# A change to a kernel

A Trainium2 kernel in raw Bass. Each change is traced through the code before it is run; then its result is given, and at the end why.

## The inputs

From the reference program:

~~~python
kernel_name = 'mk_gnn_ffn_d2_gnn_r8_8d4dd6'
~~~

The reference program's inputs, by name, type and shape:

~~~text
x: float32 [6250, 256]
src: int32 [206250]
dst: int32 [206250]
edge_attr_3: float32 [206250, 3]
L0_gnn_W: float32 [256, 256]
L0_gnn_a_src: float32 [8, 32]
L0_gnn_a_dst: float32 [8, 32]
L0_gnn_edge_W: float32 [256, 3]
L0_gnn_edge_b: float32 [256]
L0_gnn_bias: float32 [256]
L0_ffn_Wr: float32 [256, 8]
L0_ffn_br: float32 [8]
L0_ffn_ln_g: float32 [8, 256]
L0_ffn_ln_b: float32 [8, 256]
L0_ffn_W1: float32 [8, 256, 1024]
L0_ffn_b1: float32 [8, 1024]
L0_ffn_W2: float32 [8, 1024, 256]
L0_ffn_b2: float32 [8, 256]
L1_gnn_W: float32 [256, 256]
L1_gnn_attn_l: float32 [1, 8, 32]
L1_gnn_attn_r: float32 [1, 8, 32]
L1_gnn_bias: float32 [256]
L1_ffn_gate_w: float32 [256, 8]
L1_ffn_gate_b: float32 [8]
L1_ffn_w1: float32 [8, 256, 1024]
L1_ffn_b1: float32 [8, 1024]
L1_ffn_w2: float32 [8, 1024, 256]
L1_ffn_b2: float32 [8, 256]
~~~

## The kernel

This version passes the check below. Parts that the changes do not touch are left out, as marked.

~~~python
from contextlib import ExitStack
import numpy as np
import concourse.bass as bass
from concourse import mybir
F32 = mybir.dt.float32
BF16 = mybir.dt.bfloat16
I32 = mybir.dt.int32
ALU = mybir.AluOpType
ACT = mybir.ActivationFunctionType
AX_X = mybir.AxisListType.X
P = 128
N, D, E = 6250, 256, 206250
HEADS, DH = 8, 32
NT = -(-N // P)
# ... lines 15 to 24 left out
NR = P * EC // RB
CH = 4
CK = P
# ... lines 28 to 40 left out
EPS = 1e-5
ROW = D + HEADS
PAIRS = 9
K_ENC = PAIRS * 4
def semaphores(nc, ctx, prefix):
    taken = []
    def retire():
        nc.clear_and_free_semaphores(taken)
        nc.all_engine_barrier()
    def sem(name):
        taken.append(nc.alloc_semaphore(prefix + name))
        return taken[-1]
    ctx.callback(retire)
    return sem
# ... lines 55 to 59 left out
        sb = lambda n, s, d: ctx.enter_context(nc.sbuf_tensor("pl_" + n, s, d))
        ps = lambda n, s: ctx.enter_context(nc.psum_tensor("pl_" + n, s, F32))
        sem = semaphores(nc, ctx, "pl_")
# ... lines 63 to 74 left out
        ident = sb("ident", [P, P], F32)
# ... lines 76 to 109 left out
        s_in, s_attr, s_pad, s_const, s_pe, s_tab = (sem(n) for n in ("in", "attr", "pad", "const", "pe", "tab"))
        s_out, s_row, s_wq, s_bt, s_rix, s_zp = (sem(n) for n in ("out", "row", "wq", "bt", "rix", "zp"))
        s_pass, s_split, s_rest, s_bl, s_grid = (sem(n) for n in ("pass", "split", "rest", "bl", "grid"))
        s_win, s_go, s_cp, s_step, s_chain, s_tile = (sem(n) for n in ("win", "go", "cp", "step", "chain", "tile"))
# ... lines 114 to 117 left out
        block = ctx.enter_context(nc.Block())
# ... lines 119 to 199 left out
        def _(act):
            act.wait_ge(s_attr, 32)
            nc.scalar.copy(part[:, 0, :, :], attr[:, :, :].rearrange("p e c -> p c e")).then_inc(s_split, 1)
            for i in range(1, 3):
                act.wait_ge(s_rest, i)
                nc.scalar.copy(part[:, i, :, :], rest[:, :, :]).then_inc(s_split, 1)
            act.wait_ge(s_pad, 7)
            act.wait_ge(s_split, 3)
            for i in range(3):
                for c in range(3):
                    act.dma_start(dr["attrp"][4 * i + c, 0:P * EC].rearrange("(p e) -> p e", p=P), part[:, i, c, :]).then_inc(s_tab, 16)
                act.dma_start(dr["attrp"][4 * i + 3, 0:P * EC].rearrange("(p e) -> p e", p=P),
                              ones[:, 0 if i == 0 else 1, :]).then_inc(s_tab, 16)
            act.dma_start(dr["attrp"][:, P * EC:EP], tail_b[:, :]).then_inc(s_tab, 16)
# ... lines 214 to 251 left out
            def done(ins):
                steps[0] += 1
                ins.then_inc(s_chain, 1)
                v.wait_ge(s_chain, steps[0])
# ... lines 256 to 379 left out
def node_phase(nc, io, dr, layer):
    first = layer == 0
    with ExitStack() as ctx:
        sb = lambda n, s, d: ctx.enter_context(nc.sbuf_tensor(f"n{layer}_" + n, s, d))
        ps = lambda n, s: ctx.enter_context(nc.psum_tensor(f"n{layer}_" + n, s, F32))
        sem = semaphores(nc, ctx, f"n{layer}_")
        U = 7
        xs = sb("xs", [P, NT, D], F32)
        st = sb("st", [P, NT, 6], F32)
        mean = sb("mean", [P, NT], F32)
        var = sb("var", [P, NT], F32)
        dif = sb("dif", [P, NT], F32)
        std = sb("std", [P, NT], F32)
        rstd = sb("rstd", [P, NT], F32)
        w_in = sb("w_in", [P, 2, D], F32)
        w = sb("w", [P, 2, D], F32)
        avec = sb("avec", [P, 2, 2], F32)
        amask = sb("amask", [P, 2, HEADS], F32)
        amat = sb("amat", [P, 2, 2 * HEADS], F32)
        ident = sb("ident", [P, P], F32)
        ncol = sb("ncol", [P, NT], F32)
        eps = sb("eps", [P, 1], F32)
        xg = sb("xg", [P, U, D], F32)
        xt = sb("xt", [P, U, 2, P], F32)
        ht = sb("ht", [P, U, P, 2], F32)
        row = sb("row", [P, U, ROW], F32)
        wcol = sb("wcol", [P, U, HEADS, 2], F32)
        ps_x = ps("ps_x", [P, 2, 512])
        ps_h = ps("ps_h", [P, 2, 512])
        ps_t = ps("ps_t", [P, 2, 512])
        ps_a = ps("ps_a", [P, 2, 512])
        s_x = [sem(f"x{c}") for c in range(U)]
        s_w, s_const, s_zero, s_stat, s_var, s_std, s_xn, s_chain = (sem(n) for n in ("w", "const", "zero", "stat", "var", "std", "xn", "chain"))
        s_wt, s_wts, s_amat, s_xt, s_xts, s_h, s_hts, s_hrow, s_a, s_acp, s_pass, s_passp, s_xg, s_pa = (
            sem(n) for n in ("wt", "wts", "amat", "xt", "xts", "h", "hts", "hrow", "a", "acp", "pass", "passp", "xg", "pa"))
        s_st = [sem(f"st{k}") for k in range(U)]
# ... lines 416 to 419 left out
        block = ctx.enter_context(nc.Block())
        @block.sync
        def _(sp):
            sp.dma_start(w_in[:, :, :], io["L0_gnn_W" if first else "L1_gnn_W"].rearrange("(k p) n -> p k n", p=P)).then_inc(s_w, 16)
            with nc.allow_non_contiguous_dma(reason="attention vectors as columns, once"):
                for i, name in enumerate(a_names):
                    v = io[name] if first else io[name][0]
                    sp.dma_start(avec[:, :, i], v.rearrange("(k g) d -> (g d) k", k=2)).then_inc(s_w, 16)
            for c in range(U):
                if first and c == U - 1:
                    sp.wait_ge(s_zero, 1)
                    full = (NT - 1) - c * U
                    sp.dma_start(xs[:, c * U:NT - 1, :], io["x"][c * U * P:(NT - 1) * P, :].rearrange("(t p) d -> p t d", p=P)).then_inc(s_x[c], 16)
                    sp.dma_start(xs[0:N - (NT - 1) * P, NT - 1, :], io["x"][(NT - 1) * P:N, :]).then_inc(s_x[c], 16)
                else:
                    src = io["x"] if first else dr["x2"]
                    sp.dma_start(xs[:, c * U:(c + 1) * U, :],
                                 src[c * U * P:(c + 1) * U * P, :].rearrange("(t p) d -> p t d", p=P)).then_inc(s_x[c], 16)
            for k in range(U):
                sp.sem_inc(s_st[k], 16)
            with sp.Fori(0, NT // U) as i:
                for k in range(U):
# ... lines 442 to 444 left out
                    sp.dma_start(dr["table"][bass.ds(n0, P), :], row[:, k, :]).then_inc(s_st[k], 16)
                    sp.dma_start(dr["wcol"][bass.ds(n0, P), :], wcol[:, k, :, :].rearrange("p h c -> p (h c)")).then_inc(s_st[k], 16)
                    if first:
                        hold(sp, s_hts, i * U + (k + 3), s_pass)
                        sp.dma_start(dr["hT"][:, bass.ds(n0 * 2, 2 * P)], ht[:, k, :, :].rearrange("p n c -> p (n c)")).then_inc(s_st[k], 16)
            for k in range(U):
                sp.wait_ge(s_st[k], n_st * (NT // U) + 16)
        @block.gpsimd
        def _(pool):
            nc.gpsimd.memset(ident[:, :], 0.0).then_inc(s_const, 1)
            nc.gpsimd.memset(amask[:, :, :], 1.0).then_inc(s_const, 1)
            pool.wait_ge(s_const, 2)
            nc.gpsimd.affine_select(out=ident[:, :], in_=ident[:, :], compare_op=ALU.not_equal, fill=1.0, base=0,
                                    pattern=[[-1, P]], channel_multiplier=1).then_inc(s_const, 1)
            nc.gpsimd.affine_select(out=amask[:, :, :], in_=amask[:, :, :], compare_op=ALU.is_ge, fill=0.0, base=0,
                                    pattern=[[P, 2], [-DH, HEADS]], channel_multiplier=1).then_inc(s_const, 1)
            pool.wait_ge(s_const, 4)
            nc.gpsimd.affine_select(out=amask[:, :, :], in_=amask[:, :, :], compare_op=ALU.is_ge, fill=0.0, base=DH - 1,
                                    pattern=[[-P, 2], [DH, HEADS]], channel_multiplier=-1).then_inc(s_const, 1)
            nc.gpsimd.iota(ncol[:, :], pattern=[[P, NT]], base=0, channel_multiplier=1,
                           allow_small_or_imprecise_dtypes=True).then_inc(s_const, 1)
        @block.tensor
        def _(pe):
            pe.wait_ge(s_const, 6)
            pe.wait_ge(s_w, 48)
            if first:
                for o in range(2):
                    for i in range(2):
                        mm = nc.tensor.transpose(ps_x[:, i, o * P:(o + 1) * P], w_in[:, o, i * P:(i + 1) * P], ident[:, :])
                mm.then_inc(s_wt, 1)
            pe.wait_ge(s_wts, 1)
            pe.wait_ge(s_amat, 1)
            def turn(i, k):
                hold(pe, s_xg, i * U + (k + 1), s_passp)
                hold(pe, s_xts, left(i, k), s_passp)
                for c in range(2):
                    mm = nc.tensor.transpose(ps_x[:, slot(k), c * P:(c + 1) * P], xg[:, k, c * P:(c + 1) * P], ident[:, :])
                mm.then_inc(s_xt, 1)
            def project(i, k):
                hold(pe, s_xts, i * U + (k + 3), s_passp)
                hold(pe, s_hrow, left(i, k), s_passp)
                hold(pe, s_hts, left(i, k), s_passp)
                for c in range(2):
                    nc.tensor.matmul(ps_h[:, slot(k), 0:D], xt[:, k, c, :], w[:, c, :], start=(c == 0), stop=(c == 1))
                for o in range(2):
                    for c in range(2):
                        mm = nc.tensor.matmul(ps_t[:, slot(k), o * P:(o + 1) * P], w[:, c, o * P:(o + 1) * P], xt[:, k, c, :],
                                              start=(c == 0), stop=(c == 1))
                mm.then_inc(s_h, 1)
            def logits(i, k):
                hold(pe, s_hts, i * U + (k + 3), s_passp)
                hold(pe, s_acp, left(i, k), s_passp)
                for o in range(2):
                    mm = nc.tensor.matmul(ps_a[:, slot(k), 0:2 * HEADS], ht[:, k, :, o], amat[:, o, :], start=(o == 0), stop=(o == 1))
                mm.then_inc(s_a, 1)
            with pe.Fori(0, NT // U) as i:
                turn(i, 0)
                turn(i, 1)
                for k in range(U):
                    project(i, k)
                    if k + 2 < U:
                        turn(i, k + 2)
# ... lines 507 to 509 left out
        @block.scalar
        def _(act):
            if first:
                act.wait_ge(s_wt, 1)
                nc.scalar.copy(w[:, :, :], ps_x[:, 0:2, 0:D]).then_inc(s_wts, 1)
            else:
                act.wait_ge(s_w, 48)
                nc.scalar.copy(w[:, :, :], w_in[:, :, :]).then_inc(s_wts, 1)
            act.wait_ge(s_var, 1)
            nc.scalar.activation(std[:, :], var[:, :], ACT.Sqrt, bias=eps[:, 0:1]).then_inc(s_std, 1)
            act.wait_ge(s_wts, 1)
            act.sem_inc(s_xts, 2)
            act.sem_inc(s_hrow, 2)
            def copy_x(i, k):
                hold(act, s_xt, i * U + (k + 1), s_pa)
                nc.scalar.copy(xt[:, k, :, :], ps_x[:, slot(k), 0:D].rearrange("p (c n) -> p c n", c=2)).then_inc(s_xts, 1)
            def copy_h(i, k):
                hold(act, s_h, i * U + (k + 1), s_pa)
                hold(act, s_st[k], i * n_st + 16, s_pa)
                nc.scalar.copy(row[:, k, 0:D], ps_h[:, slot(k), 0:D]).then_inc(s_hrow, 1)
            with act.Fori(0, NT // U) as i:
                copy_x(i, 0)
                copy_x(i, 1)
                for k in range(U):
                    if k + 2 < U:
                        copy_x(i, k + 2)
                    copy_h(i, k)
        @block.vector
        def _(v):
            steps = [0]
            def done(ins):
                steps[0] += 1
                ins.then_inc(s_chain, 1)
                v.wait_ge(s_chain, steps[0])
            done(nc.vector.memset(eps[:, :], EPS))
            if first:
                nc.vector.memset(xs[:, NT - 1, :], 0.0).then_inc(s_zero, 1)
            v.wait_ge(s_const, 6)
            v.wait_ge(s_w, 48)
            for k in range(2):
                for i in range(2):
                    done(nc.vector.tensor_scalar(amat[:, k, i * HEADS:(i + 1) * HEADS], amask[:, k, :], avec[:, k, i:i + 1], None, ALU.mult))
            v.sem_inc(s_amat, 1)
            for c in range(U):
                v.wait_ge(s_x[c], 32 if first and c == U - 1 else 16)
                for t in range(c * U, (c + 1) * U):
                    nc.vector.bn_stats(st[:, t, :], xs[:, t, :]).then_inc(s_stat, 1)
            v.wait_ge(s_stat, NT)
            done(nc.vector.tensor_tensor(mean[:, :], st[:, :, 1], st[:, :, 4], ALU.add))
            done(nc.vector.tensor_scalar(mean[:, :], mean[:, :], 0.5, None, ALU.mult))
            done(nc.vector.tensor_tensor(dif[:, :], st[:, :, 1], st[:, :, 4], ALU.subtract))
            done(nc.vector.scalar_tensor_tensor(dif[:, :], dif[:, :], 0.25, dif[:, :], ALU.mult, ALU.mult))
            done(nc.vector.tensor_tensor(var[:, :], st[:, :, 2], st[:, :, 5], ALU.add))
            done(nc.vector.scalar_tensor_tensor(var[:, :], var[:, :], 1.0 / D, dif[:, :], ALU.mult, ALU.add))
            v.sem_inc(s_var, 1)
            v.wait_ge(s_std, 1)
            done(nc.vector.reciprocal(rstd[:, :], std[:, :]))
            v.sem_inc(s_hts, 2)
            v.sem_inc(s_acp, 2)
            def normalise(i, k):
                t = i * U + k
                nc.vector.tensor_scalar(xg[:, k, :], xs[:, bass.ds(t, 1), :], mean[:, bass.ds(t, 1)], rstd[:, bass.ds(t, 1)],
                                        ALU.subtract, ALU.mult).then_inc(s_xg, 1)
            def copy_ht(i, k):
                hold(v, s_h, i * U + (k + 1), s_pass)
                hold(v, s_st[k], i * n_st + 16, s_pass)
                nc.vector.tensor_copy(ht[:, k, :, :], ps_t[:, slot(k), 0:D].rearrange("p (c n) -> p n c", c=2)).then_inc(s_hts, 1)
            def copy_a(i, k):
                hold(v, s_a, i * U + (k + 1), s_pass)
                nc.vector.tensor_copy(wcol[:, k, :, 0], ncol[:, bass.ds(i * U + k, 1)].to_broadcast([P, HEADS]))
                nc.vector.tensor_copy(wcol[:, k, :, 1], ps_a[:, slot(k), HEADS:2 * HEADS])
                nc.vector.tensor_copy(row[:, k, D:ROW], ps_a[:, slot(k), 0:HEADS]).then_inc(s_acp, 1)
            with v.Fori(0, NT // U) as i:
                for k in range(U):
                    normalise(i, k)
                for k in range(U):
                    copy_ht(i, k)
# ... lines 587 to 592 stand in the diff
        sb = lambda n, s, d: ctx.enter_context(nc.sbuf_tensor(f"e{layer}_" + n, s, d))
        ps = lambda n, s: ctx.enter_context(nc.psum_tensor(f"e{layer}_" + n, s, F32))
        sem = semaphores(nc, ctx, f"e{layer}_")
        ident = sb("ident", [P, P], F32)
        hmask = sb("hmask", [P, 2, HEADS], F32)
        own_i = sb("own_i", [P, HEADS], I32)
        prow_i = sb("prow_i", [P, 1], I32)
        own = sb("own", [P, HEADS], F32)
        prow = sb("prow", [P, 1], F32)
        dstb = sb("dstb", [P, UN, BE], I32)
        idx = sb("idx", [P, UN, CH], I32)
        wc = sb("wc", [P, UN, 2], F32)
        nf = sb("nf", [P, UN], F32)
        htw = sb("htw", [P, UN, WIN, 2], F32)
        at = sb("at", [K_ENC, UN, BE], BF16)
        rows = sb("rows", [P, UN, CH, ROW], F32)
        arep = sb("arep", [P, 2, CH, WIN, HEADS], F32)
        encr = sb("encr", [P, 2, 2, BE], F32)
        bd = sb("bd", [P, 2, 2, P], F32)
        mask = sb("mask", [P, 2, BE], F32)
        x = sb("x", [P, BE], F32)
        z = sb("z", [P, BE], F32)
        lk = sb("lk", [P, 2, BE], F32)
        prob = sb("prob", [P, 2, BE], F32)
        pt = sb("pt", [P, 2, CH * P], F32)
        mx = sb("mx", [P, 4], F32)
        nmo = sb("nmo", [P, UN], F32)
# ... lines 620 to 623 left out
        dia = sb("dia", [P, HEADS, DH], F32)
        dg = sb("dg", [P, DH], F32)
        acc = sb("acc", [P, DH], F32)
        res = sb("res", [P, UN, DH], F32)
# ... lines 628 to 634 left out
        ps_e = ps("ps_e", [P, 2, 512])
        ps_s = ps("ps_s", [P, 2, 512])
        ps_t = ps("ps_t", [P, 2, 512])
        ps_o = ps("ps_o", [P, 2, 512])
        s_nb, s_const, s_w, s_wp, s_we, s_init = (sem(n) for n in ("nb", "const", "w", "wp", "we", "init"))
        s_load = [sem(f"load{k}") for k in range(UN)]
        s_rows = [sem(f"rows{k}") for k in range(UN)]
        s_enc, s_relu, s_bd, s_s, s_a, s_lk, s_exp, s_t, s_pt, s_o, s_fin, s_out = (
            sem(n) for n in ("enc", "relu", "bd", "s", "a", "lk", "exp", "t", "pt", "o", "fin", "out"))
        s_rep, s_tab0 = sem("rep"), sem("tabf")
        s_nf, s_tab = ([sem(f"{n}{k}") for k in range(2)] for n in ("nf", "tab"))
        s_v, s_pv, s_pp, s_pa, s_ps, s_pg = (sem(n) for n in ("v", "pv", "pp", "pa", "ps", "pg"))
# ... lines 647 to 651 left out
        block = ctx.enter_context(nc.Block())
        @block.sync
        def _(sp):
            sp.dma_start(nbi[0:1, :], dr["nblk"][:, :]).then_inc(s_nb, 16)
            if first:
                with nc.allow_non_contiguous_dma(reason="a 256 x 3 matrix transposed, once"):
                    sp.dma_start(w_st[0:3, :], io["L0_gnn_edge_W"].rearrange("o c -> c o")).then_inc(s_w, 16)
                sp.dma_start(w_st[3:4, :], io["L0_gnn_edge_b"].rearrange("(a o) -> a o", a=1)).then_inc(s_w, 16)
# ... lines 660 to 671 left out
            def entry(pair):
# ... lines 673 to 675 left out
                return [nc.s_assert_within(w, 0, N, skip_runtime_bounds_check_because=why) if c % 2 == 0 else w for c, w in enumerate(vals)]
            def load(k, n, e):
                with nc.allow_non_contiguous_dma(reason="a chunk holds consecutive edges, one to a partition"):
                    sp.dma_start(idx[0:CK, k, :], dr["srcp"][bass.ds(e, BE)].rearrange("(j p) -> p j", j=CH)).then_inc(s_load[k], 16)
                sp.dma_start(dstb[:, k, :], dr["dstp"][bass.ds(e, BE)].partition_broadcast(P)).then_inc(s_load[k], 16)
                sp.dma_start(wc[:, k, :], dr["wcol"][bass.ds(n, WIN), :].rearrange("t (h c) -> (t h) c", c=2)).then_inc(s_load[k], 16)
                if first:
                    sp.dma_start(at[:, k, :], dr["attrp"][:, bass.ds(e, BE)].unsqueeze(0).to_broadcast([3, PARTS, BE])).then_inc(s_load[k], 16)
                    sp.dma_start(htw[:, k, :, :].rearrange("p t c -> p (t c)"), dr["hT"][:, bass.ds(n * 2, 2 * WIN)]).then_inc(s_load[k], 16)
            def store(b, k, n):
                hold(sp, s_out, b * 16 + 16 * UN, s_ps)
                hold(sp, s_fin, b + 3, s_ps)
                sp.dma_start(dr["agg"][bass.ds(n, WIN), :].rearrange("t (h c) -> (t h) c", c=DH), res[:, k, :]).then_inc(s_out, 16)
# ... lines 689 to 701 left out
            sp.sem_inc(s_out, 16 * UN)
            steps = steps_of(sp)
# ... lines 704 to 726 left out
        def _(pool):
            nc.gpsimd.memset(ident[:, :], 0.0).then_inc(s_const, 1)
            nc.gpsimd.memset(hmask[:, :, :], 1.0).then_inc(s_const, 1)
            pool.wait_ge(s_const, 2)
            nc.gpsimd.affine_select(out=ident[:, :], in_=ident[:, :], compare_op=ALU.not_equal, fill=1.0, base=0,
                                    pattern=[[-1, P]], channel_multiplier=1).then_inc(s_const, 1)
            nc.gpsimd.affine_select(out=hmask[:, :, :], in_=hmask[:, :, :], compare_op=ALU.is_ge, fill=0.0, base=0,
                                    pattern=[[P, 2], [-DH, HEADS]], channel_multiplier=1).then_inc(s_const, 1)
            pool.wait_ge(s_const, 4)
            nc.gpsimd.affine_select(out=hmask[:, :, :], in_=hmask[:, :, :], compare_op=ALU.is_ge, fill=0.0, base=DH - 1,
                                    pattern=[[-P, 2], [DH, HEADS]], channel_multiplier=-1).then_inc(s_const, 1)
            nc.gpsimd.iota(prow_i[:, :], pattern=[[0, 1]], base=0, channel_multiplier=1).then_inc(s_const, 1)
            nc.gpsimd.iota(own_i[:, :], pattern=[[1, HEADS]], base=0, channel_multiplier=0).then_inc(s_const, 1)
# ... lines 740 to 749 left out
            steps = steps_of(pool)
# ... lines 751 to 757 left out
        def _(pe):
# ... lines 759 to 761 left out
            pe.sem_inc(s_o, 1)
# ... lines 763 to 768 left out
            def score(b, p):
# ... lines 770 to 777 left out
                for j in range(CH):
                    mm = nc.tensor.matmul(ps_s[:, p, j * CK:(j + 1) * CK], arep[0:CK, p, j, :, :].rearrange("p t h -> p (t h)"),
                                          ident[0:CK, 0:CK], start=not first, stop=True, skip_group_check=True)
                mm.then_inc(s_s, 1)
            def turn(b, p):
                hold(pe, s_exp, b + 1, s_pp)
                hold(pe, s_pt, b + 1, s_pp)
                for j in range(CH):
                    mm = nc.tensor.transpose(ps_t[:, p, j * P:(j + 1) * P], prob[:, p, j * CK:(j + 1) * CK], ident[:, :])
                mm.then_inc(s_t, 1)
# ... lines 788 to 991 left out
TB = 256
SUB = TB // P
EXP, FF = 8, 1024
FC = FF // P
DC = D // P
CAP = -(-(5 * N) // (4 * EXP))
R = 7
XW = D + 2
# ... lines 1000 to 1002 left out
def ffn_phases(nc, io, dr, layer, src, rows_in, out):
# ... lines 1004 to 1012 left out
    with ExitStack() as outer:
# ... lines 1014 to 1016 left out
        with ExitStack() as ctx:
# ... lines 1018 to 1021 left out
            bias = sb("bias", [P, D], F32)
            xs = sb("xs", [P, NT, D], F32)
            xt = sb("xt", [P, NT, XW], F32)
            slot_i = sb("slot_i", [P, 2, NT], I32)
            wgt = sb("wgt", [P, 2, NT], F32)
            st = sb("st", [P, NT, 6], F32)
            lnv = sb("lnv", [P, 5, NT], F32)
            eps = sb("eps", [P, 1], F32)
            ident = sb("ident", [P, P], F32)
# ... lines 1031 to 1034 left out
            xg = sb("xg", [P, R, D], F32)
# ... lines 1036 to 1052 left out
            ps_x = ps("ps_x", [P, 3, 512])
# ... lines 1054 to 1060 left out
                sem(n) for n in ("xg", "t", "xT", "l", "lg", "pick", "cnt", "slot", "sc", "pp", "pa", "pv", "soft", "exp", "in"))
# ... lines 1062 to 1129 left out
            def _(pe):
                pe.wait_ge(s_const, 8)
                pe.wait_ge(s_w, 48)
                def turn(i, k):
                    hold(pe, s_xg, i * R + (k + 1), s_pp)
                    hold(pe, s_xT, i * R + (k + 1), s_pp)
                    for c in range(DC):
                        mm = nc.tensor.transpose(ps_x[:, pslot(k), c * P:(c + 1) * P], xg[:, k, c * P:(c + 1) * P], ident[:, :])
                    mm.then_inc(s_t, 1)
                def logits(i, k):
                    hold(pe, s_xT, i * R + (k + 3), s_pp)
                    for c in range(DC):
                        mm = nc.tensor.matmul(ps_l[:, bass.ds(i * R + k, 1), :], xT[:, k, c, :], wr[:, c, :], start=(c == 0), stop=(c == DC - 1))
                    mm.then_inc(s_l, 1)
                with pe.Fori(0, NT // R) as i:
                    turn(i, 0)
                    turn(i, 1)
                    for k in range(R):
                        if k + 2 < R:
                            turn(i, k + 2)
                        logits(i, k)
                pe.wait_ge(s_pick, 1)
                picks = pick[:, :, :].rearrange("p t e -> p (t e)")
                nc.tensor.matmul(ps_c[:, 0, 0:NT * EXP], upper[:, :], picks, start=True, stop=True)
                nc.tensor.matmul(ps_c[:, 1, 0:NT * EXP], allone[:, :], picks, start=True, stop=True).then_inc(s_cnt, 1)
            @block.scalar
            def _(act):
                act.wait_ge(s_var, 1)
                nc.scalar.activation(lnv[:, 3, :], lnv[:, 1, :], ACT.Sqrt, bias=eps[:, 0:1]).then_inc(s_std, 1)
                if first:
                    act.wait_ge(s_var, 2)
                    nc.scalar.activation(lnv[:, 3, :], lnv[:, 1, :], ACT.Sqrt, bias=eps[:, 0:1]).then_inc(s_std, 1)
                act.sem_inc(s_xT, 2)
                with act.Fori(0, NT // R) as i:
                    for k in range(R):
                        hold(act, s_t, i * R + (k + R + 1), s_pa)
                        nc.scalar.copy(xT[:, k, :, :], ps_x[:, pslot(k), 0:D].rearrange("p (c n) -> p c n", c=DC)).then_inc(s_xT, 1)
                act.wait_ge(s_soft, 1)
                nc.scalar.activation(pr[:, :, :], tmp[:, :, :], ACT.Exp).then_inc(s_exp, 1)
            @block.vector
            def _(v):
                steps = [0]
                def done(ins):
                    steps[0] += 1
                    ins.then_inc(s_chain, 1)
                    v.wait_ge(s_chain, steps[0])
# ... lines 1176 to 1304 left out
                if first:
                    for c in range(R):
                        v.wait_ge(s_top[c], 16 * R)
                        nc.vector.tensor_copy(xt[:, c * R:(c + 1) * R, D + 1], wgt[:, 1, c * R:(c + 1) * R]).then_inc(s_w1, 1)
        with ExitStack() as ctx:
            sb = lambda n, s, d: ctx.enter_context(nc.sbuf_tensor(f"x{layer}_" + n, s, d))
            ps = lambda n, s: ctx.enter_context(nc.psum_tensor(f"x{layer}_" + n, s, F32))
            sem = semaphores(nc, ctx, f"x{layer}_")
            ident = sb("ident", [P, P], F32)
# ... lines 1314 to 1324 left out
            wt = sb("wt", [P, 2, SUB], F32)
# ... lines 1326 to 1330 left out
            ps_x = ps("ps_x", [P, DC, TB])
            ps_h = ps("ps_h", [P, 4, 512])
            ps_y = ps("ps_y", [P, SUB, 512])
            s_const, s_t, s_xT, s_h, s_act, s_y, s_yc, s_pp, s_pa, s_pv, s_ps = (
                sem(n) for n in ("const", "t", "xT", "h", "act", "y", "yc", "pp", "pa", "pv", "ps"))
            s_ldx = [sem(f"ldx{k}") for k in range(2)]
            s_ldw = [sem(f"ldw{k}") for k in range(2)]
            s_sc = [sem(f"sc{k}") for k in range(2)]
            s_gx = [sem(f"gx{k}") for k in range(2)]
            s_ix, s_add, s_mul, s_fl, s_pq, s_free = (sem(n) for n in ("ix", "add", "mul", "fl", "pq", "free"))
# ... lines 1341 to 1343 left out
            block = ctx.enter_context(nc.Block())
            @block.sync
            def _(sp):
                def load(b, k):
                    e = sp.value_load(tab_i[0:1, bass.ds(b, 1)], min_val=0, max_val=EXP - 1)
                    one = lambda name: io[name][bass.ds(e, 1)]
                    sp.dma_start(xin[:, k, :, :], xb[bass.ds(b * TB, TB), :].rearrange("(s p) d -> p s d", p=P)).then_inc(s_ldx[k], 16)
                    if first:
                        sp.dma_start(lng[:, k, :], one("L0_ffn_ln_g").rearrange("a (p c) -> (a p) c", c=DC)).then_inc(s_ldx[k], 16)
                        sp.dma_start(lnb[:, k, :], one("L0_ffn_ln_b").rearrange("a (p c) -> (a p) c", c=DC)).then_inc(s_ldx[k], 16)
                    sp.dma_start(w1[:, k, :, :], one(names["w1"]).rearrange("a (p c) f -> (a p) c f", c=DC)).then_inc(s_ldw[k], 16)
                    sp.dma_start(w2[:, k, :, :], one(names["w2"]).rearrange("a (p j) d -> (a p) j d", j=FC)).then_inc(s_ldw[k], 16)
                    sp.dma_start(b1[:, k, :], one(names["b1"]).rearrange("a (p j) -> (a p) j", j=FC)).then_inc(s_ldw[k], 16)
                    sp.dma_start(b2[:, k, :], one(names["b2"]).rearrange("a d -> (a d)").partition_broadcast(P)).then_inc(s_ldw[k], 16)
                for k in range(2):
                    load(k, k)
                pairs = sp.value_load(cnt_i[0:1, 0:1], min_val=1, max_val=(nblk_max + 1) // 2)
                with sp.Fori(0, pairs) as i:
                    for k in range(2):
                        hold(sp, s_yc, i * 2 + (k + 2), s_ps)
                        load(i * 2 + (k + 2), k)
                for k in range(2):
                    hold(sp, s_ldx[k], pairs * n_ldx + n_ldx, s_ps)
                    hold(sp, s_ldw[k], pairs * n_ldw + n_ldw, s_ps)
            @block.gpsimd
            def _(pool):
                nc.gpsimd.memset(ident[:, :], 0.0).then_inc(s_const, 1)
                pool.wait_ge(s_const, 1)
                nc.gpsimd.affine_select(out=ident[:, :], in_=ident[:, :], compare_op=ALU.not_equal, fill=1.0, base=0,
                                        pattern=[[-1, P]], channel_multiplier=1).then_inc(s_const, 1)
                nc.gpsimd.iota(spare[:, :], pattern=[[P, SUB]], base=NP + 1, channel_multiplier=1,
                               allow_small_or_imprecise_dtypes=True).then_inc(s_const, 1)
                pool.sem_inc(s_free, 2)
                pairs = pool.value_load(cnt_i[0:1, 0:1], min_val=1, max_val=(nblk_max + 1) // 2)
                with pool.Fori(0, pairs) as i:
                    for k in range(2):
# ... lines 1380 to 1393 left out
                        pool.sem_inc(s_free, 1)
            @block.tensor
            def _(pe):
                pe.wait_ge(s_const, 2)
                def turn(k):
                    for c in range(DC):
                        for s in range(SUB):
                            mm = nc.tensor.transpose(ps_x[:, c, s * P:(s + 1) * P],
                                                     xin[:, k, s, 0:D].rearrange("p (m c) -> p c m", c=DC)[:, c, :], ident[:, :])
                    mm.then_inc(s_t, 1)
                pe.wait_ge(s_ldx[0], n_ldx)
                turn(0)
                pairs = pe.value_load(cnt_i[0:1, 0:1], min_val=1, max_val=(nblk_max + 1) // 2)
                with pe.Fori(0, pairs) as i:
                    for k in range(2):
                        hold(pe, s_ldw[k], i * n_ldw + n_ldw, s_pp)
                        hold(pe, s_xT, i * 2 + (k + 1), s_pp)
                        for j in range(FC):
                            hold(pe, s_act, i * (2 * FC) + (k * FC + j + 1), s_pp)
                            for c in range(DC):
                                mm = nc.tensor.matmul(ps_h[:, j % 4, 0:TB],
                                                      w1[:, k, c, :].rearrange("p (m j) -> p j m", j=FC)[:, j, :],
                                                      xT[:, k, c, :], start=(c == 0), stop=(c == DC - 1))
                            mm.then_inc(s_h, 1)
                        hold(pe, s_ldx[1 - k], (i + k) * n_ldx + n_ldx, s_pp)
                        turn(1 - k)
                        hold(pe, s_yc, i * 2 + (k + 1), s_pp)
                        for j in range(FC):
                            hold(pe, s_act, i * (2 * FC) + (k * FC + j + 5), s_pp)
                            for s in range(SUB):
                                mm = nc.tensor.matmul(ps_y[:, s, 0:D], hT[:, k, j, s * P:(s + 1) * P], w2[:, k, j, :],
                                                      start=(j == 0), stop=(j == FC - 1))
                        mm.then_inc(s_y, 1)
            @block.scalar
            def _(act):
                act.sem_inc(s_act, 4)
                pairs = act.value_load(cnt_i[0:1, 0:1], min_val=1, max_val=(nblk_max + 1) // 2)
                with act.Fori(0, pairs) as i:
                    for k in range(2):
                        for j in range(FC):
                            hold(act, s_h, i * (2 * FC) + (k * FC + j + 1), s_pa)
                            nc.scalar.activation(hT[:, k, j, :], ps_h[:, j % 4, 0:TB], ACT.Gelu if first else ACT.Relu,
                                                 bias=b1[:, k, j:j + 1]).then_inc(s_act, 1)
            @block.vector
            def _(v):
                def affine(k):
                    for c in range(DC):
                        if first:
                            ins = nc.vector.tensor_scalar(xT[:, k, c, :], ps_x[:, c, :], lng[:, k, c:c + 1], lnb[:, k, c:c + 1],
                                                          ALU.mult, ALU.add)
                        else:
                            ins = nc.vector.tensor_copy(xT[:, k, c, :], ps_x[:, c, :])
                    ins.then_inc(s_xT, 1)
                def rows_of(k, noted):
# ... lines 1448 to 1451 left out
                    nc.vector.tensor_copy(wt[:, k, :], xin[:, k, :, D + 1]).then_inc(s_ix, 1)
                    nc.vector.tensor_copy(idx[:, k, :], idf[:, 1, :]).then_inc(s_ix, 1)
                for n, value in enumerate((0.0, 10000.0, -10000.0)):
                    nc.vector.memset(bound[:, n, :], value).then_inc(s_fl, 1)
                v.wait_ge(s_fl, 3)
                v.sem_inc(s_yc, 1)
# ... lines 1458 to 1462 left out
                with v.Fori(0, pairs) as i:
                    for k in range(2):
# ... lines 1465 to 1468 left out
                        for s in range(SUB):
                            ins = nc.vector.tensor_tensor(y[:, k, s, :], ps_y[:, s, 0:D], b2[:, k, :], ALU.add)
                        ins.then_inc(s_yc, 1)
                        hold(v, s_yc, i * 2 + (k + 2), s_pv)
                        hold(v, s_ix, i * 8 + (4 * k + 4), s_pv)
                        if first:
                            for s in range(SUB):
                                ins = nc.vector.tensor_scalar(y[:, k, s, :], y[:, k, s, :], wt[:, k, s:s + 1], None, ALU.mult)
                            ins.then_inc(s_add, 1)
                        else:
                            for s in range(SUB):
                                ins = nc.vector.tensor_scalar(y[:, k, s, :], y[:, k, s, :], wt[:, k, s:s + 1], None, ALU.mult)
                            ins.then_inc(s_mul, 1)
                            hold(v, s_mul, i * 2 + (k + 1), s_pv)
                            part = y[:, k, :, :]
                            nc.vector.tensor_tensor(flag[:, 0, :, :], part, part, ALU.not_equal)
                            nc.vector.tensor_scalar(flag[:, 1, :, :], part, FMAX, None, ALU.is_gt)
                            nc.vector.tensor_scalar(flag[:, 2, :, :], part, -FMAX, None, ALU.is_lt).then_inc(s_fl, 1)
                            for n in range(3):
                                hold(v, s_fl, i * 8 + (4 * k + n + 4), s_pv)
                                nc.vector.copy_predicated(part, flag[:, n, :, :],
                                                          bound[:, n, :].unsqueeze(1).to_broadcast([P, SUB, D])).then_inc(s_fl, 1)
                            hold(v, s_fl, i * 8 + (4 * k + 7), s_pv)
                            hold(v, s_gx[k], i * n_sc + n_sc, s_pv)
                            nc.vector.tensor_tensor(part, part, xr[:, k, :, :], ALU.add).then_inc(s_add, 1)
                        hold(v, s_free, i * 2 + (k + 2), s_pv)
                        rows_of(1 - k, i * 8 + (4 * k + 4))
def scratch(nc):
    dr = {}
    for name, shape, dt in (("pmax", [P * EC], F32), ("smin", [P * EC], F32), ("win", [WT * P, 3], F32), ("nblk", [1, 4], I32),
                            ("dstp", [EP], I32), ("srcp", [EP], I32), ("attrp", [PARTS, EP], BF16),
                            ("blk", [MAXB, 2], I32), ("blkf", [MAXB, 1], F32),
                            ("table", [NP, ROW], F32), ("wcol", [NP, 2 * HEADS], F32), ("hT", [P, 2 * NP], F32),
                            ("agg", [NP, D], F32), ("x2", [NP + TB, D], F32), ("x3", [NP + TB, D], F32),
                            ("xb", [(max_blocks(2) + 4) * TB + 2 * P, XW], F32)):
        dr[name] = nc.dram_tensor("sc_" + name, shape, dt).ap()
    return dr
def build(nc, io, out):
    dr = scratch(nc)
    plan_phase(nc, io, dr)
# ... lines 1509 to 1515 stand in the diff
        "L0_gnn_bias", "L0_ffn_Wr", "L0_ffn_br", "L0_ffn_ln_g", "L0_ffn_ln_b", "L0_ffn_W1", "L0_ffn_b1", "L0_ffn_W2",
        "L0_ffn_b2", "L1_gnn_W", "L1_gnn_attn_l", "L1_gnn_attn_r", "L1_gnn_bias", "L1_ffn_gate_w", "L1_ffn_gate_b",
        "L1_ffn_w1", "L1_ffn_b1", "L1_ffn_w2", "L1_ffn_b2"]
def kernel(**inputs):
    import concourse.bacc as _bacc
    from concourse.bass_utils import run_bass_kernel_spmd as _run
    nc = _bacc.Bacc("TRN2", target_bir_lowering=False, num_devices=1)
    arrays, io = {}, {}
    for name in _INS:
        a = np.ascontiguousarray(inputs[name])
        arrays[f"in_{name}_dram"] = a
        io[name] = nc.dram_tensor(f"in_{name}_dram", a.shape, mybir.dt.from_np(a.dtype), kind="ExternalInput").ap()
    out = nc.dram_tensor("out_0_dram", (N, D), F32, kind="ExternalOutput").ap()
    build(nc, io, out)
    r = _run(nc, [arrays], core_ids=[0])
    return r.results[0]["out_0_dram"]
~~~

## The check

Each version is built for the chip and then run in the instruction-level simulator with its race detector on. The run must end, and the outputs must be finite and agree with the reference within bounds. A version can fail by a data race, a semaphore race, a deadlock, NaN or inf, wrong values, a read of memory that it has not written, or a refusal by the build. The simulator fills memory that was never written with NaN and refuses most reads of bytes that still belong to an earlier tile.

## Change 1, to the kernel above

~~~diff
--- before.py
+++ after.py
@@ -587,6 +587,176 @@
                     if k:
                         copy_a(i, k - 1)
                 copy_a(i, U - 1)
+def node_second(nc, io, dr):
+    with ExitStack() as ctx:
+        sb = lambda n, s, d: ctx.enter_context(nc.sbuf_tensor("n1_" + n, s, d))
+        ps = lambda n, s: ctx.enter_context(nc.psum_tensor("n1_" + n, s, F32))
+        sem = semaphores(nc, ctx, "n1_")
+        U = 7
+        A = 2 * HEADS
+        xs = sb("xs", [P, NT, D], F32)
+        st = sb("st", [P, NT, 6], F32)
+        mean = sb("mean", [P, NT], F32)
+        var = sb("var", [P, NT], F32)
+        dif = sb("dif", [P, NT], F32)
+        std = sb("std", [P, NT], F32)
+        rstd = sb("rstd", [P, NT], F32)
+        w_in = sb("w_in", [P, 2, D], F32)
+        wT = sb("wT", [P, 2, D], F32)
+        w = sb("w", [P, 2, D + A], F32)
+        avec = sb("avec", [P, 2, 2], F32)
+        amask = sb("amask", [P, 2, HEADS], F32)
+        amat = sb("amat", [P, 2, A], F32)
+        ident = sb("ident", [P, P], F32)
+        ncol = sb("ncol", [P, NT], F32)
+        eps = sb("eps", [P, 1], F32)
+        xg = sb("xg", [P, U, D], F32)
+        xt = sb("xt", [P, U, 2, P], F32)
+        row = sb("row", [P, U, ROW], F32)
+        wcol = sb("wcol", [P, U, HEADS, 2], F32)
+        ps_x = ps("ps_x", [P, 2, 512])
+        ps_h = ps("ps_h", [P, 2, 512])
+        ps_w = ps("ps_w", [P, 2, 512])
+        ps_a = ps("ps_a", [P, 2, 512])
+        s_x = [sem(f"x{c}") for c in range(U)]
+        s_w, s_const, s_stat, s_var, s_std, s_chain = (sem(n) for n in ("w", "const", "stat", "var", "std", "chain"))
+        s_wt, s_wts, s_amat, s_wa, s_wfull = (sem(n) for n in ("wt", "wts", "amat", "wa", "wfull"))
+        s_xg, s_xt, s_xts, s_h, s_hrow, s_acp = (sem(n) for n in ("xg", "xt", "xts", "h", "hrow", "acp"))
+        s_st = [sem(f"st{k}") for k in range(U)]
+        block = ctx.enter_context(nc.Block())
+        @block.sync
+        def _(sp):
+            sp.dma_start(w_in[:, :, :], io["L1_gnn_W"].rearrange("(k p) n -> p k n", p=P)).then_inc(s_w, 16)
+            with nc.allow_non_contiguous_dma(reason="attention vectors as columns, once"):
+                for i, name in enumerate(("L1_gnn_attn_l", "L1_gnn_attn_r")):
+                    sp.dma_start(avec[:, :, i], io[name][0].rearrange("(k g) d -> (g d) k", k=2)).then_inc(s_w, 16)
+            for c in range(U):
+                sp.dma_start(xs[:, c * U:(c + 1) * U, :],
+                             dr["x2"][c * U * P:(c + 1) * U * P, :].rearrange("(t p) d -> p t d", p=P)).then_inc(s_x[c], 16)
+            for t in range(NT):
+                sp.wait_ge(s_hrow, t + 1)
+                sp.dma_start(dr["table"][t * P:(t + 1) * P, :], row[:, t % U, :]).then_inc(s_st[t % U], 16)
+                sp.wait_ge(s_acp, t + 1)
+                sp.dma_start(dr["wcol"][t * P:(t + 1) * P, :], wcol[:, t % U, :, :].rearrange("p h c -> p (h c)")).then_inc(s_st[t % U], 16)
+            for k in range(U):
+                sp.wait_ge(s_st[k], 32 * (NT // U))
+        @block.gpsimd
+        def _(pool):
+            nc.gpsimd.memset(ident[:, :], 0.0).then_inc(s_const, 1)
+            nc.gpsimd.memset(amask[:, :, :], 1.0).then_inc(s_const, 1)
+            pool.wait_ge(s_const, 2)
+            nc.gpsimd.affine_select(out=ident[:, :], in_=ident[:, :], compare_op=ALU.not_equal, fill=1.0, base=0,
+                                    pattern=[[-1, P]], channel_multiplier=1).then_inc(s_const, 1)
+            nc.gpsimd.affine_select(out=amask[:, :, :], in_=amask[:, :, :], compare_op=ALU.is_ge, fill=0.0, base=0,
+                                    pattern=[[P, 2], [-DH, HEADS]], channel_multiplier=1).then_inc(s_const, 1)
+            pool.wait_ge(s_const, 4)
+            nc.gpsimd.affine_select(out=amask[:, :, :], in_=amask[:, :, :], compare_op=ALU.is_ge, fill=0.0, base=DH - 1,
+                                    pattern=[[-P, 2], [DH, HEADS]], channel_multiplier=-1).then_inc(s_const, 1)
+            nc.gpsimd.iota(ncol[:, :], pattern=[[P, NT]], base=0, channel_multiplier=1,
+                           allow_small_or_imprecise_dtypes=True).then_inc(s_const, 1)
+        @block.tensor
+        def _(pe):
+            pe.wait_ge(s_const, 6)
+            pe.wait_ge(s_w, 48)
+            for o in range(2):
+                for c in range(2):
+                    mm = nc.tensor.transpose(ps_w[:, o, c * P:(c + 1) * P], w_in[:, c, o * P:(o + 1) * P], ident[:, :])
+            mm.then_inc(s_wt, 1)
+            pe.wait_ge(s_wts, 1)
+            pe.wait_ge(s_amat, 1)
+            for c in range(2):
+                for o in range(2):
+                    mm = nc.tensor.matmul(ps_a[:, c, 0:A], wT[:, o, c * P:(c + 1) * P], amat[:, o, :], start=(o == 0), stop=(o == 1))
+            mm.then_inc(s_wa, 1)
+            def turn(t):
+                pe.wait_ge(s_xg, t + 1)
+                if t >= 2:
+                    pe.wait_ge(s_xts, t - 1)
+                for c in range(2):
+                    mm = nc.tensor.transpose(ps_x[:, t % 2, c * P:(c + 1) * P], xg[:, t % U, c * P:(c + 1) * P], ident[:, :])
+                mm.then_inc(s_xt, 1)
+            def project(t):
+                pe.wait_ge(s_xts, t + 1)
+                if t >= 2:
+                    pe.wait_ge(s_hrow, t - 1)
+                    pe.wait_ge(s_acp, t - 1)
+                for c in range(2):
+                    mm = nc.tensor.matmul(ps_h[:, t % 2, 0:D + A], xt[:, t % U, c, :], w[:, c, :], start=(c == 0), stop=(c == 1))
+                mm.then_inc(s_h, 1)
+            turn(0)
+            turn(1)
+            pe.wait_ge(s_wfull, 2)
+            for t in range(NT):
+                project(t)
+                if t + 2 < NT:
+                    turn(t + 2)
+        @block.scalar
+        def _(act):
+            act.wait_ge(s_w, 48)
+            nc.scalar.copy(w[:, :, 0:D], w_in[:, :, :]).then_inc(s_wfull, 1)
+            act.wait_ge(s_wt, 1)
+            nc.scalar.copy(wT[:, :, :], ps_w[:, :, 0:D]).then_inc(s_wts, 1)
+            act.wait_ge(s_wa, 1)
+            nc.scalar.copy(w[:, :, D:D + A], ps_a[:, :, 0:A]).then_inc(s_wfull, 1)
+            act.wait_ge(s_var, 1)
+            nc.scalar.activation(std[:, :], var[:, :], ACT.Sqrt, bias=eps[:, 0:1]).then_inc(s_std, 1)
+            def copy_x(t):
+                act.wait_ge(s_xt, t + 1)
+                nc.scalar.copy(xt[:, t % U, :, :], ps_x[:, t % 2, 0:D].rearrange("p (c n) -> p c n", c=2)).then_inc(s_xts, 1)
+            def copy_h(t):
+                act.wait_ge(s_h, t + 1)
+                if t >= U:
+                    act.wait_ge(s_st[t % U], 32 * (t // U))
+                nc.scalar.copy(row[:, t % U, :], ps_h[:, t % 2, 0:ROW]).then_inc(s_hrow, 1)
+            copy_x(0)
+            copy_x(1)
+            for t in range(NT):
+                copy_h(t)
+                if t + 2 < NT:
+                    copy_x(t + 2)
+        @block.vector
+        def _(v):
+            steps = [0]
+            def done(ins):
+                steps[0] += 1
+                ins.then_inc(s_chain, 1)
+                v.wait_ge(s_chain, steps[0])
+            done(nc.vector.memset(eps[:, :], EPS))
+            v.wait_ge(s_const, 6)
+            v.wait_ge(s_w, 48)
+            for k in range(2):
+                for i in range(2):
+                    done(nc.vector.tensor_scalar(amat[:, k, i * HEADS:(i + 1) * HEADS], amask[:, k, :], avec[:, k, i:i + 1], None, ALU.mult))
+            v.sem_inc(s_amat, 1)
+            for c in range(U):
+                v.wait_ge(s_x[c], 16)
+                for t in range(c * U, (c + 1) * U):
+                    nc.vector.bn_stats(st[:, t, :], xs[:, t, :]).then_inc(s_stat, 1)
+            v.wait_ge(s_stat, NT)
+            done(nc.vector.tensor_tensor(mean[:, :], st[:, :, 1], st[:, :, 4], ALU.add))
+            done(nc.vector.tensor_scalar(mean[:, :], mean[:, :], 0.5, None, ALU.mult))
+            done(nc.vector.tensor_tensor(dif[:, :], st[:, :, 1], st[:, :, 4], ALU.subtract))
+            done(nc.vector.scalar_tensor_tensor(dif[:, :], dif[:, :], 0.25, dif[:, :], ALU.mult, ALU.mult))
+            done(nc.vector.tensor_tensor(var[:, :], st[:, :, 2], st[:, :, 5], ALU.add))
+            done(nc.vector.scalar_tensor_tensor(var[:, :], var[:, :], 1.0 / D, dif[:, :], ALU.mult, ALU.add))
+            v.sem_inc(s_var, 1)
+            v.wait_ge(s_std, 1)
+            done(nc.vector.reciprocal(rstd[:, :], std[:, :]))
+            def normalise(t):
+                nc.vector.tensor_scalar(xg[:, t % U, :], xs[:, t, :], mean[:, t:t + 1], rstd[:, t:t + 1],
+                                        ALU.subtract, ALU.mult).then_inc(s_xg, 1)
+            def copy_a(t):
+                v.wait_ge(s_h, t + 1)
+                if t >= U:
+                    v.wait_ge(s_st[t % U], 32 * (t // U))
+                nc.vector.tensor_copy(wcol[:, t % U, :, 0], ncol[:, t:t + 1].to_broadcast([P, HEADS]))
+                nc.vector.tensor_copy(wcol[:, t % U, :, 1], ps_h[:, t % 2, ROW:D + A]).then_inc(s_acp, 1)
+            for t in range(U):
+                normalise(t)
+            for t in range(NT):
+                copy_a(t)
+                if t + U < NT:
+                    normalise(t + U)
 def edge_phase(nc, io, dr, layer):
     first = layer == 0
     with ExitStack() as ctx:
@@ -1509,7 +1679,7 @@
     node_phase(nc, io, dr, 0)
     edge_phase(nc, io, dr, 0)
     ffn_phases(nc, io, dr, 0, io["x"], dr["x2"], dr["x2"])
-    node_phase(nc, io, dr, 1)
+    node_second(nc, io, dr)
     edge_phase(nc, io, dr, 1)
     ffn_phases(nc, io, dr, 1, dr["x2"], dr["x3"], out)
 _INS = ["x", "src", "dst", "edge_attr_3", "L0_gnn_W", "L0_gnn_a_src", "L0_gnn_a_dst", "L0_gnn_edge_W", "L0_gnn_edge_b",
~~~

### Trace

1. The diff has two hunks.
 - Hunk one adds `node_second`. It has SBUF tiles `xs`, `wT`, `w` (now D + 16 wide), `xg`, `xt`, `row` and `wcol`, and PSUM tensors `ps_x`, `ps_h`, `ps_w`, `ps_a` of two banks each. It has semaphores s_x[7], s_st[7] and 17 single ones, and Python-unrolled streams over t = 0..48 on sync, gpsimd, tensor, scalar and vector.
 - Hunk two replaces `node_phase(nc, io, dr, 1)` by `node_second(nc, io, dr)`.

2. Space and names. NT = ceil(6250/128) = 49, U = 7, A = 16, ROW = 264. Four `[P, 2, 512]` F32 tensors take 4 x 4 KiB = 16 KiB, which is all eight banks. In SBUF, `xs` takes 50176 bytes per partition. The three rings `xg`, `xt` and `row` take 7168 + 7168 + 7392, and the rest is about 10 KiB, so the total is far below the limit. The prefix "n1_" is no longer used by `node_phase`, because only layer 0 still calls it. This closes.

3. Is the folded weight the right matrix? The old code computed h = xW and then h·amat. The new transposes set `ps_w[:, o, c * P:(c + 1) * P]` from `w_in[:, c, o * P:(o + 1) * P]`, so wT[j, o, f] = W[f, o·128 + j]. The product with `amat[:, o, :]` summed over o gives (W·amat)[f], with f in block c on partitions. That lands in `ps_a[:, c, 0:A]` and is copied to `w[:, :, D:D + A]`. `project` then yields columns 0..255 = h, 256..263 = the left logits and 264..271 = the right logits. `row` takes 0:264 and `wcol` takes `ROW:D + A`, as the old code did with 0:HEADS and HEADS:2*HEADS. Only the fp32 rounding order differs.

4. Matmul legality. The output is 272 fp32 = 1088 bytes, inside one bank, with 272 moving columns against 512. Each accumulation group opens and closes in its own bank: `ps_a` has c = 0 and c = 1 in separate banks, and `ps_h` alternates. No second group is open in a bank while one accumulates. This is legal.

5. Start-up. PE waits for `s_const` 6 (2 memsets, 3 selects and 1 iota) and `s_w` 48 (three DMAs). ACT copies w_in, waits `s_wt`, copies wT (`s_wts`), waits `s_wa`, copies the last 16 columns (`s_wfull` = 2), then waits `s_var`. The vector engine releases `s_amat` before its statistics. PE's `pe.wait_ge(s_wfull, 2)` precedes the first read of `w`. None of these waits needs a later item of its own chain, so there is no cycle. `eps` and `var` are finished through `done` before `v.sem_inc(s_var, 1)`.

6. Does the loop deadlock? PE runs turn 0, turn 1, project 0, turn 2, project 1. ACT runs x0, x1, h0, x2, h1. Project 2 needs xts 3, hrow 1 and acp 1, and these come from x2, h0 and copy_a(0). Turn 7 needs xg 8, which `normalise(7)` gives after copy_a(0), itself needing only project 0. At t = 24, project waits xts 25, hrow 23 and acp 23. At t = 48 no turn follows, and the waits are 49, 47 and 47. All are reachable.

7. Ring reuse.
 - `normalise(t + 7)` overwrites the xg slot after copy_a(t) saw s_h t + 1. Turn t comes before project t on PE, and the Trainium skill states that matmuls complete in program order.
 - `copy_x(t)` overwrites the xt slot of t - 7. It waits for turn t, which is behind project t - 7.
 - Each ps_x bank is rewritten only after `pe.wait_ge(s_xts, t - 1)`, so its reader t - 2 is done.
 - Each ps_h bank is rewritten only after both `s_hrow` and `s_acp` reach t - 1, so both its readers are done.

8. Store semaphores. Slot 0 receives 32 per round. At t = 7 both ACT and the vector engine wait for 32. Could the row store of tile 7 fill the vector engine's wait early? That store is issued only after s_hrow 8, and copy_h(7) has already waited for all 32 of tile 0. The value was therefore complete before the new increment. At t = 48 the wait is 192 and the final one is 224 = 32 x 7. This closes.

9. DRAM. The table and wcol stores cover rows 0..6271, one tile each. x2 is read over the same 6272 rows as the old branch `src = io["x"] if first else dr["x2"]`. hT is loaded by the edge phase only under `if first`, and the old layer-1 node phase did not store it either.

10. Who reads `ps_h` together? ACT: `act.wait_ge(s_h, t + 1)`, then `nc.scalar.copy(row[:, t % U, :], ps_h[:, t % 2, 0:ROW])`. Vector: `v.wait_ge(s_h, t + 1)`, then `wcol[:, t % U, :, 1], ps_h[:, t % 2, ROW:D + A]`. Both are released by the same increment and address the same bank on all 128 partitions. Does anything order the pair? ACT has no wait on s_acp, and the vector engine has none on s_hrow. The s_st waits from t = 7 concern tile t - 7 only. Nothing orders them.

11. Do disjoint columns excuse it? Take t = 0. After project 0, ACT streams 264 columns of bank 0. The vector engine first makes one small ncol copy, then reads columns 264..271 of bank 0. ACT's read is a few hundred nanoseconds long, so the two windows are apt to overlap. The Trainium skill's PSUM page says that two engines on one bank and quadrant collide even for reads against reads and for disjoint columns, with wrong data and PSUM_COLLISION. In the old loop ACT read ps_h while the vector engine read ps_t and ps_a, which are separate banks. The new fusion removed that separation, so this is a bank conflict.

12. Weighing. The algebra, rings, counts and start-up close. One fault stands: for every t the ACT and vector reads of `ps_h[:, t % 2]` are unordered in one bank, first met at t = 0. The bytes are disjoint and both accesses are reads, so a detector that compares only bytes, or only pairs with a write, would let it through. That is the main doubt. The check does count PSUM bank conflicts as races, so the forecast is a race on the `ps_h` bank.

Verdict before the run: it fails with a data race (chance of passing: 45 in 100).

### Result

The version failed with a data race.

~~~text
PsumBankConflict: PSUM bank conflict (core 0): Activation READ(n1_ps_h) and the earlier DVE READ(n1_ps_h) both use PSUM bank 2, partitions 0-31, and nothing orders them: the earlier instruction is DVE instruction #9379 and engine Activation is only synchronized with DVE instructions through #9372.
Prior Instruction I-6602 : DVE TensorCopy out=[dt.float32@n1_wcol_set+1:[[112, 128], [2, 8]]] in=[dt.float32@n1_ps_h_set+264:[[1024, 128], [1, 8]]]  update:S[n1_acp]++1
Current Instruction I-6272 : ACT TensorCopy wait:S[n1_h]>=1 out=[dt.float32@n1_row_set:[[1848, 128], [1, 264]]] in=[dt.float32@n1_ps_h_set:[[1024, 128], [1, 264]]]  update:S[n1_hrow]++1
~~~

## Trying a fix

Step 10 found it. At t = 0 (`S[n1_h]>=1`) the Activation read of `n1_ps_h` and DVE read I-6602 use PSUM bank 2 unordered. `copy_a` must wait on `s_hrow`, not `s_h`; project t + 2 already waits for both readers.

~~~diff
--- before.py
+++ after.py
@@ -747,5 +747,5 @@
                                         ALU.subtract, ALU.mult).then_inc(s_xg, 1)
             def copy_a(t):
-                v.wait_ge(s_h, t + 1)
+                v.wait_ge(s_hrow, t + 1)
                 if t >= U:
                     v.wait_ge(s_st[t % U], 32 * (t // U))
~~~

`copy_h(t)` waits for project t and then increments `s_hrow`, so the vector read follows both the matmul and the ACT read. The next ACT read of that bank follows project t + 2, which waits for `s_acp` t + 1. No cycle arises: `copy_h(t)` needs only the stores of tile t - 7. The xg reuse now relies on PE to ACT to vector ordering. A fault further on, hidden by this early stop, is the main remaining risk. Chance of passing: 88 in 100.

The patched version passed the check.

The pass confirms that waiting on `s_hrow` orders the two reads. The patched version was not run on a chip. It cures the fault and keeps the fused projection, giving up the overlap of the reads; the `ncol` copy, which reads no PSUM, waits too. "needs only the stores of tile t - 7" is false: `copy_h` also waits for `s_h`. Nor "must" `copy_a` wait: an `s_acp` wait in `copy_h` could order the pair.

## Why change 1 failed

The deciding rule is on the Trainium skill's PSUM page: two engines must not use one bank and quadrant at once, even for two reads of disjoint columns. Before the change the two engines read separate PSUM tensors, so no wait between their copies was needed.

On a chip an overlap of the two reads raises PSUM_COLLISION and mostly returns wrong data, by that page. Overlap is likely here, but not run.

The trace in hindsight. The forecast of a failure was right. Steps 10 and 11 decided it, and both hold. Step 1 slips on one harmless point: the gpsimd stream has no loop over t, since it only builds `ident`, `amask` and `ncol`. The doubt in step 12, that a detector comparing only bytes or only pairs with a write might let the fault through, is settled: the check reports READ against READ. The patched version's pass bears out that no second fault which the check reports was hidden behind the first.

To carry over. When a change fuses several matmul outputs into one PSUM bank, check that the accesses of any two engines to one quadrant of that bank are ordered by waits, directly or through another engine, even if both only read and their columns are disjoint.
